# First full version of a two-layer adapter, routed-LoRA and per-head FFN kernel, hand-synchronised across five engine streams with double-buffered token groups

A Trainium2 kernel in raw Bass, reviewed for correctness before it was run.

## The reference

~~~python
import numpy as np
import jax
import jax.numpy as jnp
def _softmax(x, axis=-1):
    return jax.nn.softmax(x, axis=axis)
def _gelu(x):
    return jax.nn.gelu(x, approximate=True)
def _silu(x):
    return jax.nn.silu(x)
def _sigmoid(x):
    return jax.nn.sigmoid(x)
def _layernorm(x, axis=-1, eps=1e-05):
    m = jnp.mean(x, axis=axis, keepdims=True)
    v = jnp.var(x, axis=axis, keepdims=True)
    return (x - m) / jnp.sqrt(v + eps)
def _scatter_add(tgt, idx, src, axis=0):
    return tgt.at[idx].add(src)
def _segment_sum(src, seg, n):
    return jax.ops.segment_sum(src, seg, n)
kernel_name = 'mk_adaln_ffn_d2_seqx_r4_25aa64'
def setup_inputs(seed: int=0):
    np.random.seed(seed)
    _w = jnp.asarray
    def _rec_inputs():
        import jax
        import jax.numpy as jnp
        _rk = jax.random.key(seed)
        x = -7.109e-05 + 0.9999 * jax.random.normal(jax.random.fold_in(_rk, 1), (32, 64, 1024), jnp.float32)
        _lenS = 64 - jax.random.randint(jax.random.fold_in(_rk, 7), (32,), 0, max(1, 64 // 4) + 1, jnp.int32)
        _lenS2 = 64 - jax.random.randint(jax.random.fold_in(_rk, 8), (32,), 0, max(1, 64 // 4) + 1, jnp.int32)
        itok_B_0_15 = jax.random.randint(jax.random.fold_in(_rk, 11), (32,), 0, 16, jnp.int32)
        return (x, itok_B_0_15)
    x, itok_B_0_15 = _rec_inputs()
    def _L0_cond_setup():
        import jax, jax.numpy as jnp
        import numpy as np
        MAX_LORAS = 16
        IN, OUT = (1024, 1024)
        B, S = (8, 512)
        key = jax.random.key(seed)
        k1, k2, k3 = jax.random.split(key, 3)
        x = jax.random.normal(k1, (B, S, IN), dtype=jnp.float32)
        adapter_ids = jax.random.randint(k2, (B,), 0, MAX_LORAS)
        weight = jax.random.normal(k3, (MAX_LORAS, OUT, IN), dtype=jnp.float32) * 0.02
        return {'x': x, 'adapter_ids': adapter_ids, 'weight': weight}
    _L0_cond_all = _L0_cond_setup()
    _L0_cond_in = {k: v for k, v in _L0_cond_all.items() if k in ('weight',)}
    del _L0_cond_all
    def _L0_ffn_setup():
        import jax, jax.numpy as jnp
        import numpy as np
        B, S, D, O, E, R = (2, 1024, 1024, 1024, 8, 16)
        TOP_K = 2
        SCALING = 32.0 / 16.0
        key = jax.random.key(seed)
        k = jax.random.split(key, 6)
        x = jax.random.normal(k[0], (B, S, D), dtype=jnp.float32)
        W_base = jax.random.normal(k[1], (O, D), dtype=jnp.float32) * 0.02
        b_base = jax.random.normal(k[2], (O,), dtype=jnp.float32) * 0.02
        W_router = jax.random.normal(k[3], (E, D), dtype=jnp.float32) * 0.01
        lora_A = jax.random.normal(k[4], (E, R, D), dtype=jnp.float32) * (1.0 / np.sqrt(D))
        lora_B = jax.random.normal(k[5], (E, O, R), dtype=jnp.float32) * 0.02
        return {'x': x, 'W_base': W_base, 'b_base': b_base, 'W_router': W_router, 'lora_A': lora_A, 'lora_B': lora_B}
    _L0_ffn_all = _L0_ffn_setup()
    _L0_ffn_in = {k: v for k, v in _L0_ffn_all.items() if k in ('W_base', 'b_base', 'W_router', 'lora_A', 'lora_B')}
    del _L0_ffn_all
    def _L1_cond_setup():
        import jax, jax.numpy as jnp
        import numpy as np
        B, C, T = (64, 64, 1024)
        S, D = (16, 64)
        key = jax.random.key(seed)
        k1, k2, k3 = jax.random.split(key, 3)
        x = jax.random.normal(k1, (B, C, T), dtype=jnp.float32)
        condition = jax.random.randint(k2, (B,), 0, S, dtype=jnp.int64)
        bound = float(np.sqrt(6.0 / C))
        weights = jax.random.uniform(k3, (S, C, D), dtype=jnp.float32, minval=-bound, maxval=bound)
        return {'x': x, 'condition': condition, 'weights': weights}
    _L1_cond_all = _L1_cond_setup()
    _L1_cond_in = {k: v for k, v in _L1_cond_all.items() if k in ('weights',)}
    del _L1_cond_all
    def _L1_ffn_setup():
        import jax, jax.numpy as jnp
        import numpy as np
        B, L, H, Dh, M = (4, 512, 16, 64, 256)
        D = H * Dh
        key = jax.random.key(seed)
        kx, ku, kd, kp = jax.random.split(key, 4)
        x = jax.random.normal(kx, (B, L, D), dtype=jnp.float32)
        up = jax.random.normal(ku, (H, Dh, M), dtype=jnp.float32)
        down = jax.random.normal(kd, (H, M, Dh), dtype=jnp.float32)
        perm = jax.random.permutation(kp, D)
        return {'x': x, 'up': up, 'down': down, 'perm': perm}
    _L1_ffn_all = _L1_ffn_setup()
    _L1_ffn_in = {k: v for k, v in _L1_ffn_all.items() if k in ('up', 'down', 'perm')}
    del _L1_ffn_all
    return {'x': x, 'itok_B_0_15': itok_B_0_15, 'L0_cond_weight': _L0_cond_in['weight'], 'L0_ffn_W_base': _L0_ffn_in['W_base'], 'L0_ffn_b_base': _L0_ffn_in['b_base'], 'L0_ffn_W_router': _L0_ffn_in['W_router'], 'L0_ffn_lora_A': _L0_ffn_in['lora_A'], 'L0_ffn_lora_B': _L0_ffn_in['lora_B'], 'L1_cond_weights': _L1_cond_in['weights'], 'L1_ffn_up': _L1_ffn_in['up'], 'L1_ffn_down': _L1_ffn_in['down'], 'L1_ffn_perm': _L1_ffn_in['perm']}
def reference(x, itok_B_0_15, L0_cond_weight, L0_ffn_W_base, L0_ffn_b_base, L0_ffn_W_router, L0_ffn_lora_A, L0_ffn_lora_B, L1_cond_weights, L1_ffn_up, L1_ffn_down, L1_ffn_perm):
    import jax
    import jax.numpy as jnp
    def _L0_cond_ref(x, adapter_ids, weight):
        import jax, jax.numpy as jnp
        import numpy as np
        MAX_LORAS = 16
        IN, OUT = (1024, 1024)
        B, S = (8, 512)
        w = weight[adapter_ids]
        return jnp.einsum('bsi,boi->bso', x, w)
    def _L0_ffn_ref(x, W_base, b_base, W_router, lora_A, lora_B):
        import jax, jax.numpy as jnp
        import numpy as np
        B, S, D, O, E, R = (2, 1024, 1024, 1024, 8, 16)
        TOP_K = 2
        SCALING = 32.0 / 16.0
        d = x.shape[-1]
        n_experts = W_router.shape[0]
        xf = x.reshape(-1, d)
        logits = xf @ W_router.T
        probs = jax.nn.softmax(logits, axis=-1)
        topk_p, topk_i = jax.lax.top_k(probs, TOP_K)
        topk_p = topk_p / jnp.sum(topk_p, axis=-1, keepdims=True)
        w = jnp.sum(jax.nn.one_hot(topk_i, n_experts, dtype=xf.dtype) * topk_p[..., None], axis=1)
        h = jnp.einsum('td,erd->ter', xf, lora_A)
        lora_out = jnp.einsum('ter,eor,te->to', h, lora_B, w) * SCALING
        base = x @ W_base.T + b_base
        return base + lora_out.reshape(x.shape[:-1] + (W_base.shape[0],))
    def _L1_cond_ref(x, condition, weights):
        import jax, jax.numpy as jnp
        import numpy as np
        B, C, T = (64, 64, 1024)
        S, D = (16, 64)
        W = weights[condition]
        return jnp.einsum('bct,bcd->bdt', x, W)
    def _L1_ffn_ref(x, up, down, perm):
        import jax, jax.numpy as jnp
        import numpy as np
        B, L, H, Dh, M = (4, 512, 16, 64, 256)
        D = H * Dh
        b, l, Dm = x.shape
        h, d = (up.shape[0], up.shape[1])
        unperm = jnp.argsort(perm)
        t = x.reshape(b * l, Dm)
        t = t[:, perm]
        t = t.reshape(b * l, h, d)
        t = jnp.einsum('bhd,hdm->bhm', t, up)
        t = jax.nn.gelu(t, approximate=False)
        t = jnp.einsum('bhm,hmd->bhd', t, down)
        t = t.reshape(b * l, h * d)
        t = t[:, unperm]
        out = t.reshape(b, l, Dm)
        return out
    x = x + _L0_ffn_ref(_L0_cond_ref(x, itok_B_0_15, L0_cond_weight), L0_ffn_W_base, L0_ffn_b_base, L0_ffn_W_router, L0_ffn_lora_A, L0_ffn_lora_B)
    x = x + _L1_ffn_ref(_L1_cond_ref(x, itok_B_0_15, L1_cond_weights), L1_ffn_up, L1_ffn_down, L1_ffn_perm)
    return x
_drawn_inputs = setup_inputs
def setup_inputs(seed=0):
    import zlib
    import numpy as np
    out = dict(_drawn_inputs(seed))
    spreads = {}
    factors = {'L0_ffn_b_base': 2.933}
    for name, (base, spread) in spreads.items():
        noise = np.random.default_rng([zlib.crc32(name.encode()), seed]).standard_normal(out[name].shape)
        drawn = base * np.exp(spread * noise) if base else spread * noise
        out[name] = jnp.asarray(drawn.astype(out[name].dtype))
    for name, factor in factors.items():
        out[name] = (out[name] * factor).astype(out[name].dtype)
    return out
~~~

## The kernel

A first version; none has passed the check yet.

The kernel runs both layers over four groups of 512 tokens. Channels are kept in the permuted order of the second layer, so that one indirect gather and one indirect store per 128-channel tile replace the permute and un-permute. While group g goes through base projection, LoRA, token mixing and FFN, the tensor engine also works through the adapter products of the next group, whose weights stream through a four-slot ring. Top-2 routing is reduced to a tanh of the logit gap. The FFN up-projection uses float32r operands split into leading and remaining parts, so that accuracy stays near fp32.

~~~python
from contextlib import ExitStack
import concourse.bass as bass
from concourse import mybir
F32 = mybir.dt.float32
F32R = mybir.dt.float32r
I32 = mybir.dt.int32
ALU = mybir.AluOpType
ACT = mybir.ActivationFunctionType
AX_X = mybir.AxisListType.X
P = 128
SEQS, TOK, D = 32, 64, 1024
IDS = 16
EXPERTS, RANK = 8, 16
HEADS, HD, HIDDEN = 16, 64, 256
ER = EXPERTS * RANK
AR = ER + EXPERTS
KT = D // P
PAIRS = SEQS // 2
GP = 4
GROUPS = PAIRS // GP
GT = GP * P
STEPS = KT
RING = 4
XBUF = 4
HALF = D // 2
SIGN_BIG = -3.0e38
def build(nc, xT, ids, adapters, w_base, b_base, lora_a_router, lora_b, mix, up, down, perm, out):
    ctx = ExitStack()
    with ctx:
        def sb(name, shape, dt=F32):
            return ctx.enter_context(nc.sbuf_tensor(name, shape, dt))
        def sem(name):
            return ctx.enter_context(nc.semaphore(name))
        ring = sb("ring", [P, RING, 2, D])
        base_t = sb("base_t", [P, KT, D])
        c_t = sb("c_t", [P, 2, KT, GT])
        c_pair = sb("c_pair", [P, KT, P])
        c_tok = sb("c_tok", [P, D])
        up_hi = sb("up_hi", [P, HEADS, HIDDEN], F32R)
        up_lo = sb("up_lo", [P, HEADS, HIDDEN], F32R)
        down_sb = sb("down_sb", [P, HEADS, 2, HD])
        x_in = sb("x_in", [P, 2, KT, P])
        ar_sb = sb("ar_sb", [P, KT, AR])
        b_t = sb("b_t", [P, D])
        xres = sb("xres", [P, XBUF, GT])
        y_split = sb("y_split", [P, 2, GT], F32R)
        act_sb = sb("act_sb", [P, 4, GT])
        x1_tok = sb("x1_tok", [P, GT])
        mix_sb = sb("mix_sb", [P, GP, P])
        hw_t = sb("hw_t", [P, 2, GT])
        ident = sb("ident", [P, P])
        bias = sb("bias", [P, KT])
        ids_sb = sb("ids_sb", [1, SEQS], I32)
        perm_sb = sb("perm_sb", [P, KT], I32)
        row_in = sb("row_in", [P, KT], I32)
        row_out = sb("row_out", [P, KT], I32)
        rank_sb = sb("rank_sb", [P, EXPERTS])
        h_l = sb("h_l", [P, AR])
        hw = sb("hw", [P, ER])
        m1 = sb("m1", [P, 1])
        m2 = sb("m2", [P, 1])
        best = sb("best", [P, 2])
        gap = sb("gap", [P, 1])
        th = sb("th", [P, 1])
        score = sb("score", [P, EXPERTS])
        first = sb("first", [P, EXPERTS])
        second = sb("second", [P, EXPERTS])
        rest = sb("rest", [P, EXPERTS])
        wt = sb("wt", [P, 2])
        mixw = sb("mixw", [P, EXPERTS])
        up_raw = c_t[:, 1, :, :].rearrange("p k t -> p (k t)").rearrange("p (h m) -> p h m", h=HEADS)
        base_rows = act_sb[:, :, :].rearrange("p a t -> p (a t)").rearrange("p (b i) -> p b i", b=2)
        b_rows = c_tok[:, :].rearrange("p (j e) -> p j e", j=KT)
        def bank(name):
            return ctx.enter_context(nc.psum_tensor(name, [P, GT], F32))
        acc = [bank("acc0"), bank("acc1")]
        c_ps, tr_ps, y_ps = bank("c_ps"), bank("tr_ps"), bank("y_ps")
        u_ps = [bank("u_ps0"), bank("u_ps1")]
        d_ps = bank("d_ps")
        ids_in, perm_in, ar_in, up_in, down_in = (sem(n) for n in ("ids_in", "perm_in", "ar_in", "up_in", "down_in"))
        b_in, bias_in = sem("b_in"), sem("bias_in")
        base_in = [sem(f"base_in{i}") for i in range(2)]
        x_in_in = [sem(f"x_in_in{i}") for i in range(2)]
        slot_in = [sem(f"slot_in{i}") for i in range(RING)]
        xres_in = [sem(f"xres_in{i}") for i in range(XBUF)]
        stored = [sem(f"stored{i}") for i in range(XBUF)]
        mix_in = sem("mix_in")
        waited = sem("waited")
        consts, ident_ok, rows_ok = sem("consts"), sem("ident_ok"), sem("rows_ok")
        row_in_step, row_out_step = sem("row_in_step"), sem("row_out_step")
        setup_tr, setup_ev, up_hi_ok, up_ok = sem("setup_tr"), sem("setup_ev"), sem("up_hi_ok"), sem("up_ok")
        block_done, c_tok_ok, c_tr_done, c_pair_ok, c_t_ok = (
            sem(n) for n in ("block_done", "c_tok_ok", "c_tr_done", "c_pair_ok", "c_t_ok"))
        router_done, gap_ok, tanh_ok, chain, hw_ok, hw_tr_done, hw_t_ok = (
            sem(n) for n in ("router_done", "gap_ok", "tanh_ok", "chain", "hw_ok", "hw_tr_done", "hw_t_ok"))
        c_done, x1_ok, t_done, x1_tok_ok, y_done, y_hi_ok, y_ok = (
            sem(n) for n in ("c_done", "x1_ok", "t_done", "x1_tok_ok", "y_done", "y_hi_ok", "y_ok"))
        u_done, act_ok, d_done, fin_ok = (sem(n) for n in ("u_done", "act_ok", "d_done", "fin_ok"))
        x_rows = xT.rearrange("d (g t) -> (d g) t", t=GT)
        out_rows = out.rearrange("d (g t) -> (d g) t", t=GT)
        bias_rows = b_base.rearrange("(d a) -> d a", a=1)
        block = ctx.enter_context(nc.Block())
        @block.sync
        def _(sp):
            sp.dma_start(ids_sb[:, :], ids.rearrange("(a s) -> a s", a=1)).then_inc(ids_in, 16)
            sp.dma_start(perm_sb[:, :], perm).then_inc(perm_in, 16)
            sp.wait_ge(ids_in, 16)
            def load_pair(q, half):
                tokens = xT[:, bass.ds(q * P, P)].rearrange("(k p) t -> p k t", p=P)
                sp.dma_start(x_in[:, half, :, :], tokens).then_inc(x_in_in[half], 16)
                chosen = [sp.value_load(ids_sb[0:1, bass.ds(2 * q + z, 1)], min_val=0, max_val=IDS - 1)
                          for z in range(2)]
                for k in range(KT):
                    slot = k % RING
                    if not (isinstance(q, int) and q == 0 and k < RING):
                        sp.wait_ge(block_done, q * KT + k - RING + 1)
                    for z in range(2):
                        sp.dma_start(ring[:, slot, z, :],
                                     adapters[bass.ds(chosen[z], 1), k * P:(k + 1) * P, :]
                                     .rearrange("a p o -> p (a o)")).then_inc(slot_in[slot], 16)
            load_pair(0, 0)
            load_pair(1, 1)
            with sp.Fori(1, PAIRS // 2) as t:
                for half in range(2):
                    sp.wait_ge(block_done, (t * 2 + half - 1) * KT)
                    load_pair(t * 2 + half, half)
        @block.gpsimd
        def _(pool):
            pool.memset(ident[:, :], 0.0).then_inc(ident_ok, 1)
            pool.wait_ge(ident_ok, 1)
            pool.affine_select(out=ident[:, :], in_=ident[:, :], compare_op=ALU.not_equal, fill=1.0, base=0,
                               pattern=[[-1, P]], channel_multiplier=1).then_inc(ident_ok, 1)
            pool.iota(rank_sb[:, :], pattern=[[-1, EXPERTS]], base=EXPERTS, channel_multiplier=0,
                      allow_small_or_imprecise_dtypes=True).then_inc(consts, 1)
            pool.memset(mix_sb[:, :, :], 0.0).then_inc(consts, 1)
            def gather(dst, table, rows, signal):
                pool.indirect_dma_start(dst, None, table, bass.IndirectOffsetOnAxis(ap=rows, axis=0)) \
                    .then_inc(signal, 16)
            pool.wait_ge(perm_in, 16)
            for j in range(KT):
                gather(b_rows[:, j, :], lora_b, perm_sb[:, j:j + 1], b_in)
            for j in range(KT):
                gather(bias[:, j:j + 1], bias_rows, perm_sb[:, j:j + 1], bias_in)
            pool.wait_ge(rows_ok, 2)
            def next_row(rows, stepped, j, n):
                pool.tensor_scalar(rows[:, j:j + 1], rows[:, j:j + 1], 1, None, ALU.add).then_inc(stepped, 1)
                pool.wait_ge(stepped, n + 1)
                on_its_own()
            def on_its_own():
                pool.sem_inc(waited, 1)
            def keep_pair(q, parity, place):
                pool.wait_ge(c_pair_ok, q * 2 + 2)
                pool.tensor_copy(c_t[:, bass.ds(parity, 1), :, place * P:(place + 1) * P]
                                 .rearrange("p a k t -> p (a k) t"), c_pair[:, :, :]).then_inc(c_t_ok, 1)
            def store(g, j):
                next_row(row_out, row_out_step, j, g * STEPS + j)
                pool.wait_ge(fin_ok, g * STEPS + j + 1)
                on_its_own()
                pool.indirect_dma_start(out_rows, bass.IndirectOffsetOnAxis(ap=row_out[:, j:j + 1], axis=0),
                                        xres[:, j % XBUF, :], None).then_inc(stored[j % XBUF], 16)
            def refill(g, j):
                b = j % XBUF
                pool.wait_ge(stored[b], (g * (STEPS // XBUF) + j // XBUF + 1) * 16)
                on_its_own()
                nj = (j + XBUF) % STEPS
                next_row(row_in, row_in_step, nj, g * STEPS + j + XBUF)
                gather(xres[:, b, :], x_rows, row_in[:, nj:nj + 1], xres_in[b])
            for j in range(KT):
                if j >= 2:
                    pool.wait_ge(setup_tr, j)
                gather(base_rows[:, j % 2, :], w_base, perm_sb[:, j:j + 1], base_in[j % 2])
                if j >= KT - XBUF:
                    s = j - (KT - XBUF)
                    next_row(row_in, row_in_step, s, s)
                    gather(xres[:, s, :], x_rows, row_in[:, s:s + 1], xres_in[s])
                if j % 2 == 1 and j > 1:
                    keep_pair(j // 2 - 1, 0, j // 2 - 1)
            keep_pair(GP - 1, 0, GP - 1)
            with pool.Fori(0, GROUPS - 1) as g:
                for j in range(STEPS):
                    if j % 2 == 1:
                        keep_pair(g * GP + GP + j // 2, (g + 1) % 2, j // 2)
                    store(g, j)
                    refill(g, j)
            g = GROUPS - 1
            for j in range(STEPS):
                store(g, j)
                if j < STEPS - XBUF:
                    refill(g, j)
            for b in range(XBUF):
                pool.wait_ge(stored[b], GROUPS * (STEPS // XBUF) * 16)
        @block.tensor
        def _(pe):
            def transposes(dst, srcs, signal):
                for i, src in enumerate(srcs):
                    last = pe.transpose(dst[i // 4][:, (i % 4) * P:(i % 4 + 1) * P], src, ident[:, :])
                last.then_inc(signal, 1)
            def adapter_block(q, k):
                slot = k % RING
                use = q * (KT // RING) + k // RING
                pe.wait_ge(slot_in[slot], use * 32 + 32)
                for h in range(2):
                    for z in range(2):
                        last = pe.matmul(acc[h][z * TOK:(z + 1) * TOK, :], x_half[:, k, z * TOK:(z + 1) * TOK],
                                         ring[:, slot, z, h * HALF:(h + 1) * HALF],
                                         start=(k == 0), stop=(k == KT - 1), skip_group_check=True)
                last.then_inc(block_done, 1)
            x_half = None
            def adapter_blocks(q, place, ks):
                nonlocal x_half
                x_half = x_in[:, place % 2, :, :]
                for k in ks:
                    if k == 0:
                        uses = (q - place % 2) // 2 if isinstance(q, int) else None
                        pe.wait_ge(x_in_in[place % 2], (uses + 1) * 16 if uses is not None
                                   else x_uses(place) * 16)
                        if not (isinstance(q, int) and q == 0):
                            pe.wait_ge(c_pair_ok, q * 2)
                    adapter_block(q, k)
            group = [0]
            def x_uses(place):
                return group[0] * (GP // 2) + GP // 2 + place // 2 + 1
            def turn(q):
                pe.wait_ge(c_tok_ok, q * 2 + 2)
                transposes(acc, [c_tok[:, k * P:(k + 1) * P] for k in range(KT)], c_tr_done)
            def router(q, s=None):
                pe.wait_ge(c_pair_ok, q * 2 + 2)
                if s is not None:
                    pe.wait_ge(x1_tok_ok, s)
                for k in range(KT):
                    last = pe.matmul(tr_ps[:, 0:AR], c_pair[:, k, :], ar_sb[:, k, :],
                                     start=(k == 0), stop=(k == KT - 1))
                last.then_inc(router_done, 1)
            def turn_hw(q):
                pe.wait_ge(hw_ok, q + 1)
                pe.transpose(tr_ps[:, 0:P], hw[:, :], ident[:, :]).then_inc(hw_tr_done, 1)
            def base(j, parity, ks):
                for k in ks:
                    pe.matmul(c_ps[:, :], base_t[:, k, j * P:(j + 1) * P], one(c_t[:, bass.ds(parity, 1), k, :]),
                              start=(k == 0), stop=False)
            def one(ap):
                return ap.rearrange("p a t -> p (a t)")
            def lora(g, j):
                if j == 0:
                    pe.wait_ge(hw_t_ok, g * GP + GP)
                pe.matmul(c_ps[:, :], b_t[:, j * P:(j + 1) * P], one(hw_t[:, bass.ds(g % 2, 1), :]),
                          start=False, stop=True).then_inc(c_done, 1)
            def to_tokens(g, j):
                pe.wait_ge(x1_ok, g * STEPS + j + 1)
                if j % 2 == 0 and not (isinstance(g, int) and g == GROUPS - 1 and j > 0):
                    pe.wait_ge(hw_t_ok, g * GP + GP + j // 2)
                elif j > 0:
                    pe.wait_ge(x1_tok_ok, g * STEPS + j)
                transposes([tr_ps], [xres[:, j % XBUF, p * P:(p + 1) * P] for p in range(GP)], t_done)
            def mix_tokens(g, j):
                pe.wait_ge(x1_tok_ok, g * STEPS + j + 1)
                if j == 0:
                    pe.wait_ge(mix_in, (g * 2 * GP + 2 * GP) * 16)
                for p in range(GP):
                    last = pe.matmul(y_ps[:, p * P:(p + 1) * P], x1_tok[:, p * P:(p + 1) * P], mix_sb[:, p, :],
                                     start=True, stop=True)
                last.then_inc(y_done, 1)
            def up_half(g, j, head):
                s = g * STEPS + j
                if head == 0:
                    pe.wait_ge(y_ok, s + 1)
                for m in range(2):
                    if head == 1:
                        pe.wait_ge(act_ok, s * 4 + m + 1)
                    for w in (up_hi, up_lo):
                        last = pe.matmul(u_ps[m][:, :], w[:, 2 * j + head, m * P:(m + 1) * P],
                                         y_split[:, head, :], start=(w is up_hi), stop=(w is up_lo))
                    last.then_inc(u_done, 1)
            def down_heads(g, j):
                pe.wait_ge(act_ok, (g * STEPS + j) * 4 + 4)
                for m in range(2):
                    for head in range(2):
                        last = pe.matmul(d_ps[head * HD:(head + 1) * HD, :], down_sb[:, 2 * j + head, m, :],
                                         act_sb[:, 2 * head + m, :], start=(m == 0), stop=(m == 1),
                                         skip_group_check=True)
                last.then_inc(d_done, 1)
            pe.wait_ge(ident_ok, 2)
            pe.wait_ge(b_in, KT * 16)
            transposes(u_ps, [b_rows[:, j, :] for j in range(KT)], setup_tr)
            def turn_base(j):
                pe.wait_ge(base_in[j % 2], (j // 2 + 1) * 16)
                pe.wait_ge(setup_ev, 2 * j + 2)
                transposes(u_ps, [base_rows[:, j % 2, k * P:(k + 1) * P] for k in range(KT)], setup_tr)
            adapter_blocks(0, 0, range(KT))
            turn_base(0)
            turn_base(1)
            for q in range(1, GP):
                turn(q - 1)
                turn_base(2 * q)
                if q == 1:
                    pe.wait_ge(ar_in, 16)
                else:
                    pe.wait_ge(hw_t_ok, q - 1)
                router(q - 1)
                adapter_blocks(q, q, range(KT))
                turn_hw(q - 1)
                turn_base(2 * q + 1)
            turn(GP - 1)
            pe.wait_ge(hw_t_ok, GP - 1)
            router(GP - 1)
            pe.wait_ge(setup_ev, 2 * KT + 2)
            pe.wait_ge(c_t_ok, GP)
            base(0, 0, range(KT))
            turn_hw(GP - 1)
            pe.wait_ge(up_ok, 1)
            pe.wait_ge(down_in, 16)
            def steps(g, more):
                group[0] = g
                for j in range(STEPS):
                    place = j // 2
                    q = g * GP + GP + place
                    ks = range(0, KT // 2) if j % 2 == 0 else range(KT // 2, KT)
                    if j > 0:
                        up_half(g, j - 1, 0)
                        if j % 2 == 0 and more:
                            turn(q - 1)
                            up_half(g, j - 1, 1)
                            router(q - 1, g * STEPS + j)
                            base(j, g % 2, range(KT))
                            turn_hw(q - 1)
                        else:
                            base(j, g % 2, range(0, KT // 2))
                            up_half(g, j - 1, 1)
                            base(j, g % 2, range(KT // 2, KT))
                        down_heads(g, j - 1)
                    lora(g, j)
                    if more:
                        adapter_blocks(q, place, ks[0:1])
                    to_tokens(g, j)
                    if more:
                        adapter_blocks(q, place, ks[1:2])
                    mix_tokens(g, j)
                    if more:
                        adapter_blocks(q, place, ks[2:4])
                up_half(g, STEPS - 1, 0)
                if more:
                    q = g * GP + 2 * GP - 1
                    turn(q)
                up_half(g, STEPS - 1, 1)
                if more:
                    router(q, g * STEPS + STEPS)
                    pe.wait_ge(c_t_ok, g * GP + 2 * GP)
                    base(0, (g + 1) % 2, range(KT))
                    turn_hw(q)
                down_heads(g, STEPS - 1)
            with pe.Fori(0, GROUPS - 1) as g:
                steps(g, True)
            steps(GROUPS - 1, False)
        @block.scalar
        def _(act):
            act.dma_start(up_raw[0:HD, :, :], up.rearrange("d (h m) -> d h m", h=HEADS)).then_inc(up_in, 16)
            act.dma_start(up_raw[HD:P, :, :], up.rearrange("d (h m) -> d h m", h=HEADS)).then_inc(up_in, 16)
            act.dma_start(ar_sb[:, :, :], lora_a_router.rearrange("(k p) e -> p k e", p=P)).then_inc(ar_in, 16)
            act.dma_start(down_sb[:, :, :, :], down).then_inc(down_in, 16)
            def load_mix(g):
                for p in range(GP):
                    for z in range(2):
                        e = act.value_load(ids_sb[0:1, bass.ds(g * 2 * GP + 2 * p + z, 1)],
                                           min_val=0, max_val=IDS - 1)
                        act.dma_start(mix_sb[z * TOK:(z + 1) * TOK, p, z * TOK:(z + 1) * TOK],
                                      mix[bass.ds(e, 1), :, :].rearrange("a c d -> c (a d)")).then_inc(mix_in, 16)
            act.wait_ge(ids_in, 16)
            act.wait_ge(consts, 2)
            load_mix(0)
            def out_of_acc(q):
                act.wait_ge(block_done, (q + 1) * KT)
                nc.scalar.copy(c_tok[:, 0:HALF], acc[0][:, :]).then_inc(c_tok_ok, 1)
            def turned(q):
                act.wait_ge(c_tr_done, q + 1)
                if not (isinstance(q, int) and q == 0):
                    act.wait_ge(c_t_ok, q)
                nc.scalar.copy(c_pair[:, 0:KT // 2, :], acc[0][:, :].rearrange("p (k t) -> p k t", t=P)) \
                    .then_inc(c_pair_ok, 1)
            def tanh(q):
                act.wait_ge(gap_ok, q + 1)
                nc.scalar.activation(th[:, :], gap[:, :], ACT.Tanh, scale=0.5).then_inc(tanh_ok, 1)
            def gelu(g, j, i):
                act.wait_ge(u_done, (g * STEPS + j) * 4 + i + 1)
                nc.scalar.activation(act_sb[:, i, :], u_ps[i % 2][:, :], ACT.Gelu).then_inc(act_ok, 1)
            def x1_tokens(g, j):
                act.wait_ge(t_done, g * STEPS + j + 1)
                nc.scalar.copy(x1_tok[:, :], tr_ps[:, :]).then_inc(x1_tok_ok, 1)
            def y_leading(g, j):
                act.wait_ge(y_done, g * STEPS + j + 1)
                for head in range(2):
                    nc.scalar.copy(y_split[0:HD, head, :], y_ps[head * HD:(head + 1) * HD, :]).then_inc(y_hi_ok, 1)
            act.wait_ge(up_in, 32)
            nc.scalar.copy(up_hi[:, :, :], up_raw).then_inc(up_hi_ok, 1)
            act.wait_ge(setup_tr, 1)
            nc.scalar.copy(b_t[:, 0:HALF], u_ps[0][:, :]).then_inc(setup_ev, 1)
            def base_half(j):
                act.wait_ge(setup_tr, j + 2)
                nc.scalar.copy(base_t[:, 0:KT // 2, j * P:(j + 1) * P],
                               u_ps[0][:, :].rearrange("p (k o) -> p k o", o=P)).then_inc(setup_ev, 1)
            out_of_acc(0)
            base_half(0)
            base_half(1)
            for q in range(1, GP):
                turned(q - 1)
                base_half(2 * q)
                tanh(q - 1)
                out_of_acc(q)
                base_half(2 * q + 1)
            turned(GP - 1)
            tanh(GP - 1)
            def steps(g, more):
                for j in range(STEPS):
                    q = g * GP + GP + j // 2 - 1
                    if j > 0:
                        if j % 2 == 0 and more:
                            out_of_acc(q)
                        gelu(g, j - 1, 0)
                        gelu(g, j - 1, 1)
                        if j % 2 == 0 and more:
                            turned(q)
                        gelu(g, j - 1, 2)
                        gelu(g, j - 1, 3)
                        if j % 2 == 0 and more:
                            tanh(q)
                    x1_tokens(g, j)
                    y_leading(g, j)
                q = g * GP + 2 * GP - 1
                if more:
                    load_mix(g + 1)
                    out_of_acc(q)
                gelu(g, STEPS - 1, 0)
                gelu(g, STEPS - 1, 1)
                if more:
                    turned(q)
                gelu(g, STEPS - 1, 2)
                gelu(g, STEPS - 1, 3)
                if more:
                    tanh(q)
            with act.Fori(0, GROUPS - 1) as g:
                steps(g, True)
            steps(GROUPS - 1, False)
        @block.vector
        def _(dve):
            LINKS = 13
            dve.wait_ge(perm_in, 16)
            for rows in (row_in, row_out):
                nc.vector.tensor_scalar(rows[:, :], perm_sb[:, :], GROUPS, -1, ALU.mult, ALU.add).then_inc(rows_ok, 1)
            def out_of_acc(q):
                dve.wait_ge(block_done, (q + 1) * KT)
                nc.vector.tensor_copy(c_tok[:, HALF:D], acc[1][:, :]).then_inc(c_tok_ok, 1)
            def turned(q):
                dve.wait_ge(c_tr_done, q + 1)
                if not (isinstance(q, int) and q == 0):
                    dve.wait_ge(c_t_ok, q)
                nc.vector.tensor_copy(c_pair[:, KT // 2:KT, :], acc[1][:, :].rearrange("p (k t) -> p k t", t=P)) \
                    .then_inc(c_pair_ok, 1)
            def route(q):
                n = [0]
                def link(ins):
                    n[0] += 1
                    ins.then_inc(chain, 1)
                    dve.wait_ge(chain, q * LINKS + n[0])
                logits = h_l[:, ER:AR]
                dve.wait_ge(router_done, q + 1)
                link(nc.vector.tensor_copy(h_l[:, :], tr_ps[:, 0:AR]))
                link(nc.vector.reduce_max(m1[:, :], logits, AX_X))
                link(nc.vector.scalar_tensor_tensor(out=score[:, :], in0=logits, scalar=m1[:, 0:1],
                                                    in1=rank_sb[:, :], op0=ALU.is_equal, op1=ALU.mult))
                link(nc.vector.reduce_max(best[:, 0:1], score[:, :], AX_X))
                link(nc.vector.tensor_scalar(first[:, :], score[:, :], best[:, 0:1], None, ALU.is_equal))
                link(nc.vector.scalar_tensor_tensor(out=rest[:, :], in0=first[:, :], scalar=SIGN_BIG,
                                                    in1=logits, op0=ALU.mult, op1=ALU.add))
                link(nc.vector.reduce_max(m2[:, :], rest[:, :], AX_X))
                nc.vector.tensor_tensor(gap[:, :], m1[:, :], m2[:, :], ALU.subtract).then_inc(gap_ok, 1)
                link(nc.vector.scalar_tensor_tensor(out=score[:, :], in0=rest[:, :], scalar=m2[:, 0:1],
                                                    in1=rank_sb[:, :], op0=ALU.is_equal, op1=ALU.mult))
                link(nc.vector.reduce_max(best[:, 1:2], score[:, :], AX_X))
                link(nc.vector.tensor_scalar(second[:, :], score[:, :], best[:, 1:2], None, ALU.is_equal))
                dve.wait_ge(tanh_ok, q + 1)
                nc.vector.tensor_scalar(wt[:, 0:1], th[:, :], 1.0, None, ALU.add)
                link(nc.vector.tensor_scalar(wt[:, 1:2], th[:, :], -1.0, 1.0, ALU.mult, ALU.add))
                link(nc.vector.tensor_scalar(mixw[:, :], first[:, :], wt[:, 0:1], None, ALU.mult))
                link(nc.vector.scalar_tensor_tensor(out=mixw[:, :], in0=second[:, :], scalar=wt[:, 1:2],
                                                    in1=mixw[:, :], op0=ALU.mult, op1=ALU.add))
                nc.vector.tensor_tensor(hw[:, :].rearrange("p (e r) -> p e r", r=RANK),
                                        h_l[:, 0:ER].rearrange("p (e r) -> p e r", r=RANK),
                                        mixw[:, :].rearrange("p (e a) -> p e a", a=1).broadcast_to([P, EXPERTS, RANK]),
                                        ALU.mult).then_inc(hw_ok, 1)
                assert n[0] == LINKS
            def hw_turned(q, parity, place):
                dve.wait_ge(hw_tr_done, q + 1)
                nc.vector.tensor_copy(hw_t[:, bass.ds(parity, 1), place * P:(place + 1) * P]
                                      .rearrange("p a t -> p (a t)"), tr_ps[:, 0:P]).then_inc(hw_t_ok, 1)
            def layer0_out(g, j):
                b = j % XBUF
                dve.wait_ge(c_done, g * STEPS + j + 1)
                dve.wait_ge(xres_in[b], (g * (STEPS // XBUF) + j // XBUF + 1) * 16)
                nc.vector.scalar_tensor_tensor(out=xres[:, b, :], in0=c_ps[:, :], scalar=bias[:, j:j + 1],
                                               in1=xres[:, b, :], op0=ALU.add, op1=ALU.add).then_inc(x1_ok, 1)
            def y_rest(g, j):
                dve.wait_ge(y_hi_ok, (g * STEPS + j) * 2 + 2)
                for head in range(2):
                    last = nc.vector.tensor_tensor(y_split[HD:P, head, :], y_ps[head * HD:(head + 1) * HD, :],
                                                   y_split[0:HD, head, :].bitcast(F32), ALU.subtract)
                last.then_inc(y_ok, 1)
            def result(g, j):
                b = j % XBUF
                dve.wait_ge(d_done, g * STEPS + j + 1)
                nc.vector.tensor_tensor(xres[:, b, :], d_ps[:, :], xres[:, b, :], ALU.add).then_inc(fin_ok, 1)
            dve.wait_ge(up_hi_ok, 1)
            nc.vector.tensor_tensor(up_lo[:, :, :], up_raw, up_hi[:, :, :].bitcast(F32), ALU.subtract).then_inc(up_ok, 1)
            dve.wait_ge(setup_tr, 1)
            nc.vector.tensor_copy(b_t[:, HALF:D], u_ps[1][:, :]).then_inc(setup_ev, 1)
            def base_half(j):
                dve.wait_ge(setup_tr, j + 2)
                nc.vector.tensor_copy(base_t[:, KT // 2:KT, j * P:(j + 1) * P],
                                      u_ps[1][:, :].rearrange("p (k o) -> p k o", o=P)).then_inc(setup_ev, 1)
            dve.wait_ge(consts, 2)
            out_of_acc(0)
            base_half(0)
            base_half(1)
            for q in range(1, GP):
                turned(q - 1)
                base_half(2 * q)
                route(q - 1)
                out_of_acc(q)
                hw_turned(q - 1, 0, q - 1)
                base_half(2 * q + 1)
            turned(GP - 1)
            route(GP - 1)
            hw_turned(GP - 1, 0, GP - 1)
            dve.wait_ge(bias_in, KT * 16)
            def steps(g, more):
                for j in range(STEPS):
                    q = g * GP + GP + j // 2 - 1
                    if j > 0:
                        if j % 2 == 0 and more:
                            out_of_acc(q)
                            turned(q)
                            route(q)
                            hw_turned(q, (g + 1) % 2, j // 2 - 1)
                        result(g, j - 1)
                    layer0_out(g, j)
                    y_rest(g, j)
                if more:
                    q = g * GP + 2 * GP - 1
                    out_of_acc(q)
                    turned(q)
                    route(q)
                    hw_turned(q, (g + 1) % 2, GP - 1)
                result(g, STEPS - 1)
            with dve.Fori(0, GROUPS - 1) as g:
                steps(g, True)
            steps(GROUPS - 1, False)
def kernel(x, itok_B_0_15, L0_cond_weight, L0_ffn_W_base, L0_ffn_b_base, L0_ffn_W_router, L0_ffn_lora_A,
           L0_ffn_lora_B, L1_cond_weights, L1_ffn_up, L1_ffn_down, L1_ffn_perm):
    import numpy as np
    import concourse.bacc as bacc
    from concourse.bass_utils import run_bass_kernel_spmd
    x, L0_cond_weight, lora_a, lora_b, router, up, down = (
        np.asarray(a) for a in (x, L0_cond_weight, L0_ffn_lora_A, L0_ffn_lora_B, L0_ffn_W_router, L1_ffn_up, L1_ffn_down))
    arrays = {
        "xT": x.reshape(SEQS * TOK, D).T,
        "ids": np.asarray(itok_B_0_15),
        "adapters": L0_cond_weight.transpose(0, 2, 1),
        "w_base": np.asarray(L0_ffn_W_base),
        "b_base": np.asarray(L0_ffn_b_base),
        "lora_a_router": np.concatenate([lora_a.reshape(ER, D), router], axis=0).T,
        "lora_b": lora_b.transpose(1, 0, 2).reshape(D, ER),
        "mix": np.asarray(L1_cond_weights),
        "up": up.transpose(1, 0, 2).reshape(HD, HEADS * HIDDEN),
        "down": down.reshape(HEADS, 2, P, HD).transpose(2, 0, 1, 3),
        "perm": np.asarray(L1_ffn_perm).reshape(KT, P).T,
    }
    arrays = {k: np.ascontiguousarray(a) for k, a in arrays.items()}
    nc = bacc.Bacc("TRN2", target_bir_lowering=False, num_devices=1)
    args = [nc.dram_tensor(f"{k}_dram", a.shape, mybir.dt.from_np(a.dtype), kind="ExternalInput").ap()
            for k, a in arrays.items()]
    out = nc.dram_tensor("out_dram", (D, SEQS * TOK), F32, kind="ExternalOutput").ap()
    build(nc, *args, out)
    result = run_bass_kernel_spmd(nc, [{f"{k}_dram": a for k, a in arrays.items()}], core_ids=[0])
    return result.results[0]["out_dram"].T.reshape(SEQS, TOK, D)
~~~

## The check

The check is the build for the chip, then a run in the instruction-level simulator with its race detector on. The run must end, and the outputs must be finite and agree with the reference within bounds. The ways it can end:

A. it passes
B. a data race: two accesses to the same memory (SBUF, PSUM or DRAM) that nothing orders, a PSUM bank conflict among them
C. a semaphore race: a wait that different increments can meet, or an increment or clear that is not ordered with a wait and can change what the wait sees
D. deadlock or hang: instructions wait on each other for ever, whether the build finds the cycle, the simulator stops, or the run times out
E. NaN or inf turns up in an output or on the way
F. wrong values: finite, but they differ from the reference by more than the check allows
G. a read of memory that was never written or still holds another tile's data, or an access out of bounds
H. the build refuses the kernel: no space, an operand or instruction that the hardware rules do not allow, or a check of the builder such as low-precision accumulation
I. the chip stops the program with an error

## The review, before the run

**Space.** The large SBUF tensors and the small ones come to about 190 KiB per partition. The Trainium skill's SBUF page gives about 208 KiB usable. Eight `[P, 512]` fp32 PSUM tensors fill the eight banks. Fewer than 60 semaphores are used.

**Adapter ring.** Each slot use gets two DMAs of 16, and PE waits `use * 32 + 32` with `use = 2q + k//4`. The refill waits `q * KT + k - RING + 1`; for q=1, k=0 that is 5, so block 4, the last user of slot 0, is done. `x_in` reuse waits `(q-1)*8`, so pair q-2 is finished.

**acc banks and c_tok.** Blocks, evacuation, transposes and evacuation alternate through `block_done`, `c_tok_ok`, `c_tr_done` and `c_pair_ok`. Two engines increment `c_tok_ok` and `c_pair_ok`, but every wait is for the full pair. Neither engine can run ahead, because `adapter_blocks(q)` waits `c_pair_ok >= 2q`. The two z groups in one bank lie in different quadrants, so their `start` flags do not clear each other.

**tr_ps (three uses).**
- The router waits for `x1_tok_ok` in the loop, or `hw_t_ok` in setup.
- `turn_hw` waits `hw_ok`, so the `h_l` copy is done.
- `to_tokens` waits `hw_t_ok >= 4g+4+j/2` on even steps and `x1_tok_ok >= s` on odd steps. The last group's even steps after j=0 take the second branch, as they must.

**Other banks.**
- `c_ps` is rewritten only after `to_tokens` waited `x1_ok`.
- `u_ps` is guarded by `act_ok >= 4s+m+1` for head 1, and by `down_heads` (`4s+4`) for the next step.
- `y_ps` is rewritten after `up_half(...,0)` waited `y_ok`. DVE reads it only after both ACT copies.
- `d_ps` reuse follows from DVE order, with `result(j-2)` ahead of `layer0_out(j-1)`, whose `x1_ok` PE waited for.

**Aliased setup buffers.**
- `b_rows` in `c_tok` is read before `setup_tr` 1, which both writers wait for.
- `base_rows` in `act_sb` is refilled at `setup_tr >= j`, when `turn_base(j-2)` is done.
- `up_raw` in `c_t[:, 1]` is overwritten from pair 4 on, after both readers have signalled `c_pair_ok`.
- `setup_ev` totals 18, matching `2 * KT + 2`.

**xres and row indices.** Gather, `xres_in`, `x1_ok`, `d_done`, `fin_ok`, store, `stored` and refill form one chain. `stored[b]` gains 32 per group, and the wait is `(2g + j//4 + 1)*16`. `row_in_step` runs 0–3 in setup and then `8g+j+4`, consecutively. Columns 0–3 and 4–7 each reach `4*perm+g` for group g. The final `stored` wait is 128.

**Deadlock.** `turned` at steps 4 and 6 and at the group's end needs `keep_pair` calls that Pool reaches after stores of steps 0, 2 and 4, which have already finished. `base(0, next)` needs Pool j=7, which needs `fin_ok` of step 6, already given. No cycle was found in setup either.

**DVE chain.** There are 13 links, equal to `LINKS`. The unlinked `gap` and `wt[:, 0:1]` writes are followed by linked ones. The final `hw` write comes back through `hw_tr_done`.

**Layout and arithmetic.**
- The `1 ± tanh(gap/2)` weights absorb the scaling of 2.
- The rank score breaks ties towards the lowest index.
- The mix blocks are diagonal over zeroed memory.
- The hi/lo operands on partitions 0–63 and 64–127 give all four products.
- The store goes to row `perm`, which undoes the permutation. `-3.0e38` stays finite.

**Least trust.** The Pool stream deserves it. `on_its_own()` isolates dynamic waits before indirect DMAs, yet `keep_pair` and the first gather after `perm_in` lack it. They are correct by program order, provided the builder attaches the wait to the right instruction. Next comes `y_rest`. It reads PSUM at partition 64 and SBUF at partition 0, and writes partition 64. Only one input is in SBUF, so the start-partition rule on the Trainium skill's VectorE page does not bite. Dynamic parity slices such as `bass.ds((g + 1) % 2, 1)` carry some build risk. A top-2 flip from rounding is unlikely over 2048 tokens.

Chances: A 0.59, B 0.09, C 0.04, D 0.05, E 0.01, F 0.07, G 0.02, H 0.12, I 0.01.

Forecast: A

## The result

The version passed the check.

## Why

The only run shown is this version passing. No earlier try and no run with a line removed is shown, so the code carries the explanation.

**Adapter ring.** Each use of a slot adds 32 to its semaphore, and PE waits `use * 32 + 32`, the full count. SP refills only after `block_done` reaches `q * KT + k - RING + 1`, so both DMAs of the next use come after the last reader. A threshold one lower would let a load overwrite weights still being read (not run).

**Accumulators and `c_tok`.** The loop is `block_done`, `c_tok_ok`, `c_tr_done`, `c_pair_ok`. ACT and DVE both raise `c_tok_ok` and `c_pair_ok`. PE waits for the full pair, as in `pe.wait_ge(c_tok_ok, q * 2 + 2)`, and neither engine can add a second increment before PE moves on. A wait for an odd value could be met by either engine (not run).

**`tr_ps`, shared by three uses.**
- On an even step with j > 0 outside the last group, PE waits `hw_t_ok` of `g * GP + GP + j // 2`. That is exactly the number of pairs turned when `turn_hw(q - 1)` is the latest.
- Odd steps wait `x1_tok_ok`.
- The last group turns no further pairs and `hw_t_ok` stops at 16. Without the `GROUPS - 1 and j > 0` exception its step 2 would wait for 17 for ever (not run).

**`y_ps`.** ACT and DVE read the same bank. DVE waits `(g * STEPS + j) * 2 + 2`, so both ACT copies are over. Waiting for only the first copy would leave DVE's second subtraction unordered with ACT's second copy, in the same bank and the same quadrants (not run).

**Reused SBUF operands.**
- `mix_sb` is reloaded by `load_mix(g + 1)` after `y_leading(g, 7)` has waited `y_done`, so the last mixing matmul has finished.
- `y_split` is rewritten after `gelu(g, j - 1, 3)` has waited for the last up-projection.
- `act_sb` slot 0 is rewritten after a `u_done` that PE gives behind `down_heads` of the step before. The other slots follow in ACT's order.
- `x1_tok` is rewritten after `t_done`, which PE gives behind the previous `mix_tokens`.

**`xres` and row indices.** `stored[b]` gains 32 per group, and the wait is `(g * (STEPS // XBUF) + j // XBUF + 1) * 16`. The row columns start at `4*perm - 1` and are raised once per group. The values stay below 4096, exact in fp32.

**Progress.** Pool's `keep_pair` at j = 1, 3, 5, 7 needs pairs turned at steps 2, 4, 6 and the group's end. The stores Pool must finish first need `fin_ok` 1, 3, 5 and 7 of the group. DVE gives each of these one step before the turn that the same `keep_pair` waits for.

**Numbers.** `1 + tanh` and `1 - tanh` of half the gap are the two normalised weights times the scaling of 2. The hi and lo halves of `y_split` meet both `up_hi` and `up_lo`, so all four partial products are summed.

The evidence does not give the error margin, does not show whether any token came near a routing tie, and does not show whether the `on_its_own()` increments were needed.

## On a chip

No chip run is shown, so the chip's timing and its own rounding of Tanh, Gelu and float32r are open. The Trainium skill's ScalarE page describes the activation functions as table fits with per-function error budgets, and nothing shown compares the simulator's values with them.

## The review in hindsight

The forecast was right. The deciding step was counting semaphore totals against waits with real numbers. It covered the ring, `setup_ev` at 18, `row_in_step` as `8g+j+4` and `stored` ending at 128. It also checked that the stores ahead of each `keep_pair` could already finish.

There are real gaps, none of which changed the outcome. The review never closed the reuse of `mix_sb`, `y_split` and `x1_tok`, nor that of `act_sb` after setup. All four are PE operands that are rewritten inside the loop. The lines that order them are in the code: `load_mix(g + 1)` behind `y_leading`, the `u_done` waits in `gelu`, and the `t_done` wait in `x1_tokens`.

"A top-2 flip from rounding is unlikely over 2048 tokens" was asserted and not worked out.

The place named as least trusted was weakly argued. `keep_pair` issues a `tensor_copy`, not an indirect DMA, so its lacking `on_its_own()` did not fit the reason the review itself gave for that helper.

## What to carry to other kernels

In a kernel synchronised by hand across several engine streams, write each semaphore's running total per trip and compare it with each wait, including the last group, where some producers stop. Where two engines raise one semaphore, check that every waiter asks for the full sum and that neither can run a round ahead. Where ScalarE and VectorE read one PSUM bank in the same quadrant, look for a wait that separates them, since the Trainium skill's PSUM page counts read against read as a collision. List every reused operand buffer, small ones included, and name the wait that frees it.
